# A change to a kernel

A Trainium2 kernel in Tile for eight cores. Each change is traced through the code before it is run; then its result is given, and at the end why.

## The inputs

From the reference program:

~~~python
kernel_name = 'mk_macaron_d1_jaxref_r8_3f96a9'
~~~

The reference program's inputs, by name, type and shape, before any split over the cores:

~~~text
L0_attn_x: bfloat16 [2, 1024, 128]
L0_attn_W_in: bfloat16 [128, 128]
L0_attn_W_k: bfloat16 [256, 128]
L0_attn_W_v: bfloat16 [256, 128]
L0_attn_W_q: bfloat16 [256, 128]
L0_attn_W_beta: bfloat16 [256, 128]
L0_attn_b_beta: bfloat16 [8, 32]
L0_attn_W_out: bfloat16 [128, 256]
L0_ffn_centroids: bfloat16 [64, 128]
L0_ffn_expert_biases: bfloat16 [64]
L0_ffn_Ws_up: bfloat16 [128, 64]
L0_ffn_Ws_down: bfloat16 [64, 128]
L0_ffn_W_up: bfloat16 [64, 128, 64]
L0_ffn_W_down: bfloat16 [64, 64, 128]
~~~

## The kernel

This version passes the check below.

~~~python
import contextlib
from concourse import mybir
import concourse.bass as bass
from concourse.masks import make_identity
F32 = mybir.dt.float32
BF = mybir.dt.bfloat16
AF = mybir.ActivationFunctionType
OP = mybir.AluOpType
AX = mybir.AxisListType
D = 128
E = 64
NP = E // 2
TOK = 256
HALO = 64
GS = 16
W = HALO - GS
DECAY = 0.85
L = 32
C = TOK // L
T = TOK + HALO
NS = W + L
SEAM = 1.5 * 2.0 ** -7
def input_shard_spec():
    return {}
class Ctx:
    pass
def load_consts(g):
    nc, cp = g.nc, g.cp
    ins = g.ins
    g.eps = cp.tile([128, 1], F32, name="eps")
    nc.vector.memset(g.eps[:], 1e-5)
    g.junk = cp.tile([128, 1], F32, name="junk")
    g.identf = cp.tile([128, 128], F32, name="identf")
    make_identity(nc, g.identf[:])
    g.ident = cp.tile([128, 128], BF, name="ident")
    nc.vector.tensor_copy(g.ident[:], g.identf[:])
    preload(g, AF.Sqrt, g.eps)
def preload(g, func, after):
    g.nc.scalar.activation(g.junk[:1], after[:1, :1], func, scale=0.0)
def load_weights(g):
    nc, cp, ins = g.nc, g.cp, g.ins
    g.wup = cp.tile([128, E, 64], BF, name="wup")
    g.wdn = cp.tile([128, 2, NP // 2, D], BF, name="wdn")
    g.cent = cp.tile([64, D], BF, name="cent")
    g.brep = cp.tile([128, E], BF, name="brep")
    g.wsup = cp.tile([128, 128], BF, name="wsup")
    g.wsdn = cp.tile([128, D], BF, name="wsdn")
    def up(eng, lo, hi):
        eng.dma_start(out=g.wup[:, lo:hi, :], in_=ins["L0_ffn_W_up"][lo:hi, :, :].rearrange("e d f -> d e f"))
    def down(eng, a, lo, hi):
        src = ins["L0_ffn_W_down"][32 * a:32 * a + 32, :, :].rearrange("e (i r) d -> (e i) r d", i=4)
        eng.dma_start(out=g.wdn[:, a, lo:hi, :], in_=src[:, lo:hi, :])
    nc.gpsimd.memset(g.wsup[:, 64:], 0.0)
    nc.gpsimd.memset(g.wsdn[64:], 0.0)
    nc.scalar.dma_start(out=g.cent[:], in_=ins["L0_ffn_centroids"][:, :])
    nc.scalar.dma_start(out=g.brep[:], in_=ins["L0_ffn_expert_biases"][:].unsqueeze(0).to_broadcast([128, E]))
    nc.scalar.dma_start(out=g.wsup[:, :64], in_=ins["L0_ffn_Ws_up"][:, :])
    up(nc.scalar, 0, 8)
    nc.gpsimd.dma_start(out=g.wsdn[:64], in_=ins["L0_ffn_Ws_down"][:, :])
    up(nc.sync, 8, 20)
    up(nc.sync, 20, 32)
    for r in (0, 8):
        down(nc.sync, 0, r, r + 8)
    up(nc.sync, 32, 48)
    up(nc.sync, 48, 64)
    for r in (0, 8):
        down(nc.sync, 1, r, r + 8)
def load_attention_weights(g):
    nc, cp, ins = g.nc, g.cp, g.ins
    g.wnat = {}
    for n, ch in (("W_in", 1), ("W_k", 2), ("W_q", 2), ("W_v", 2), ("W_beta", 2)):
        t = cp.tile([128, ch, D], BF, name="nat_" + n)
        nc.sync.dma_start(out=t[:], in_=ins["L0_attn_" + n][:, :].rearrange("(c p) d -> p c d", p=128))
        g.wnat[n] = t
    g.wonat = cp.tile([128, 256], BF, name="nat_wo")
    nc.sync.dma_start(out=g.wonat[:], in_=ins["L0_attn_W_out"][:, :])
    g.bb = cp.tile([1, 256], BF, name="bb")
    nc.sync.dma_start(out=g.bb[:], in_=ins["L0_attn_b_beta"][:, :].rearrange("h n -> (h n)").unsqueeze(0))
def build_consts(g):
    nc, cp = g.nc, g.cp
    t = g.irep0 = cp.tile([128, 32], F32, name="irep0")
    nc.vector.tensor_reduce(t[:], g.identf[:].rearrange("p (u i) -> p i u", u=4), axis=AX.X, op=OP.add)
    g.irep = cp.tile([128, 4, 32], BF, name="irep")
    nc.vector.tensor_copy(g.irep[:], t[:].unsqueeze(1).to_broadcast([128, 4, 32]))
def build_masks(g):
    nc, cp = g.nc, g.cp
    t2 = cp.tile([128, 4], F32, name="cmask0")
    nc.vector.tensor_reduce(t2[:], g.identf[:].rearrange("p (a c x) -> p c a x", a=4, c=4), axis=AX.XY, op=OP.add)
    g.cmask = cp.tile([128, 4, 32], BF, name="cmask")
    nc.vector.tensor_copy(g.cmask[:], t2[:].unsqueeze(2).to_broadcast([128, 4, 32]))
def build_key_masks(g):
    nc, cp = g.nc, g.cp
    g.ksc = cp.tile([128, 1], F32, name="ksc")
    nc.vector.tensor_reduce(g.ksc[:], g.identf[:].rearrange("p (b x) -> p b x", x=8)[:, :, 0:4], axis=AX.XY, op=OP.add,
                            negate=True)
    g.kmask = cp.tile([128, 4, 32], BF, name="kmask")
    nc.vector.tensor_scalar(g.kmask[:], g.cmask[:], g.ksc[:], None, op0=OP.mult)
def build_rest(g):
    nc, cp = g.nc, g.cp
    g.bones = cp.tile([128, 128], BF, name="bones")
    nc.gpsimd.memset(g.bones[:], 0.0)
    for u in range(4):
        nc.gpsimd.memset(g.bones[32 * u:32 * u + 32, 32 * u:32 * u + 32], 1.0)
    g.bonesf = cp.tile([128, 128], F32, name="bonesf")
    nc.gpsimd.tensor_copy(g.bonesf[:], g.bones[:])
    g.onesf = cp.tile([128, 128], F32, name="onesf")
    nc.gpsimd.memset(g.onesf[:], 1.0)
    g.ones = cp.tile([1, 128], BF, name="ones")
    nc.gpsimd.memset(g.ones[:], 1.0)
    hmt = cp.tile([128, 8], F32, name="hmt")
    nc.gpsimd.memset(hmt[:], 1.0)
    nc.gpsimd.memset(hmt[:, 0:8:4], 0.0)
    g.hm = cp.tile([128, 1], F32, name="hm")
    pv = nc.gpsimd.partition_id()
    nc.gpsimd.tensor_copy(g.hm[:], hmt[:, bass.ds(pv, 1)])
    rk = cp.tile([128, 32], F32, name="rk")
    for i in range(32):
        nc.gpsimd.memset(rk[:, i:i + 1], -DECAY ** (GS - 1 - i) if i < GS else 0.0)
    nc.gpsimd.tensor_tensor(rk[:], rk[:], g.irep0[:], op=OP.mult)
    g.rk = rk
def build_weights(g):
    g.gw = g.cp.tile([128, 1], F32, name="gw")
    g.nc.vector.tensor_reduce(g.gw[:], g.rk[:], axis=AX.X, op=OP.add)
def alloc_scan(g):
    nc, cp = g.nc, g.cp
    NB, G = T // L, C // 2
    def zeroed(shape, name, eng):
        t = cp.tile(shape, BF, name=name)
        dims = "abcde"[:len(shape) - 1]
        eng.memset(t[:].rearrange("p %s -> p (%s)" % (" ".join(dims), " ".join(dims))).bitcast(F32), 0.0)
        return t
    g.KQ = zeroed([128, L, NB, 2, 8], "KQ", nc.gpsimd)
    g.VT = zeroed([128, L, NB, 2, 8], "VT", nc.gpsimd)
    g.DR = [[zeroed([128, 128], "DR%d_%d" % (q, k), nc.gpsimd) for k in range(3)] for q in range(G)]
    g.DH = [zeroed([128, L + 1, 128], "DH%d" % q, nc.gpsimd) for q in range(G)]
    g.xstart = [cp.tile([128, 128], BF, name="xst%d" % q) for q in range(G)]
    g.xend = [cp.tile([128, 128], BF, name="xen%d" % q) for q in range(G)]
def transpose_weight(g, bank, n):
    src = g.wnat[n]
    ch = src.shape[1]
    t = g.wT[n] = g.cp.tile([128, ch * 128], BF, name="T_" + n)
    p = bank(BF)
    for c in range(ch):
        g.nc.tensor.transpose(p[:, c * 128:c * 128 + 128], src[:, c, :], g.ident[:])
    yield 1
    g.nc.vector.tensor_copy(t[:], p[:, :ch * 128])
def transpose_w_out(g, bank):
    nc, cp = g.nc, g.cp
    wrep = cp.tile([128, 4, 2, 2, 32], BF, name="wrep")
    g.worep = cp.tile([128, 4, D], BF, name="worep")
    for c in range(2):
        yield 1
        nc.vector.tensor_copy(wrep[:, :, c], g.wonat[:].rearrange("p (h u i) -> p u h i", h=2, u=4))
        yield 1
    for h in range(0, 4, 2):
        p = bank(BF)
        for k in range(2):
            nc.tensor.transpose(p[:, k * 128:k * 128 + 128], wrep[:, h + k].rearrange("p c h i -> p (c h i)"), g.ident[:])
        yield 1
        nc.vector.tensor_copy(g.worep[:, h:h + 2, :].rearrange("p h d -> p (h d)"), p[:, :256])
        yield 1
def later(fn, *args):
    yield 1
    fn(*args)
def ln_stats(g, sb, xt, sizes):
    nc = g.nc
    k = len(sizes)
    mv = sb.tile([128, k, 2], F32, name="ln_mv", tag="ln_mv", bufs=1)
    rs = sb.tile([128, k], F32, name="ln_rs", tag="ln_rs", bufs=1)
    if min(sizes) < 128:
        nc.vector.memset(mv[:], 1.0)
    sts = [sb.tile([128, 6], F32, name="ln_st") for _ in sizes]
    for i, n in enumerate(sizes):
        nc.vector.bn_stats(sts[i][:n], xt[i][:n])
    for i, n in enumerate(sizes):
        nc.vector.bn_aggr(mv[:n, i, :], sts[i][:n])
    nc.scalar.activation(rs[:], mv[:, :, 1], AF.Sqrt, bias=g.eps[:])
    preload(g, AF.Silu, rs)
    ri = sb.tile([128, k], F32, name="ln_ri", tag="ln_ri", bufs=1)
    nc.vector.reciprocal(ri[:], rs[:])
    return mv, ri
def layernorm(g, sb, xt, sizes, outs):
    mv, ri = ln_stats(g, sb, xt, sizes)
    for i, n in enumerate(sizes):
        g.nc.vector.tensor_scalar(outs[i][:n], xt[i][:n], mv[:n, i, 0:1], ri[:n, i:i + 1], op0=OP.subtract, op1=OP.mult)
def ffn(g, src, dst, sizes, tagp, then=None, mid={}, ph_bufs=2, ahead=4, warm=0, ordered=False):
    nc, tc = g.nc, g.tc
    offs = [sum(sizes[:i]) for i in range(len(sizes))]
    tiles = list(enumerate(sizes))
    TT = sum(sizes)
    wide = len(sizes) > 2
    with tc.sbuf_pool(name=tagp + "sb", bufs=1) as sb1, tc.sbuf_pool(name=tagp + "wk", bufs=3) as sb, \
            tc.psum_pool(name=tagp + "py", bufs=1) as py, tc.psum_pool(name=tagp + "pw", bufs=1) as pw, \
            tc.psum_pool(name=tagp + "ph", bufs=ph_bufs) as p1, \
            contextlib.nullcontext() if ordered else tc.manual_schedule(engines={
                mybir.EngineType.PE, mybir.EngineType.DVE, mybir.EngineType.Activation}):
        def bank(dt=F32):
            return pw.tile([128, 512 if dt == F32 else 1024], dt, name="wb", tag="wb", bufs=3)
        if wide:
            yT = py.tile([128, TT], F32, name="yT")
        else:
            ys = [py.tile([128, D], F32, name="y%d" % i) for i in range(len(sizes))]
        def junk(n):
            for _ in range(n):
                nc.tensor.matmul((yT if wide else ys[0])[:, :128], lhsT=g.ident[:], rhs=g.ident[:], start=True, stop=True)
        xdt, idt = (BF, g.ident) if wide else (F32, g.identf)
        xT = sb1.tile([128, TT], F32, name="xT")
        xnT = sb1.tile([128, TT], BF, name="xnT")
        cwT = sb1.tile([128, 2, TT], BF, name="cwT")
        s2 = sb1.tile([128, len(sizes)], F32, name="s2")
        nc.vector.memset(s2[:], 1.0)
        pt = bank(xdt)
        for i, n in tiles:
            nc.tensor.transpose(pt[:, offs[i]:offs[i] + n], src[i][:n], idt[:n, :n])
        nc.scalar.copy(xT[:], pt[:, :TT])
        pa = bank()
        for i, n in tiles:
            nc.tensor.matmul(pa[:n, E * i:E * i + E], lhsT=xT[:, offs[i]:offs[i] + n], rhs=g.centT[:], start=True, stop=True)
        junk(warm)
        mv, ri = ln_stats(g, sb, src, sizes)
        xns = [sb1.tile([128, D], BF, name="xn%d" % i) for i in range(len(sizes))]
        for i, n in tiles:
            nc.vector.tensor_scalar(xns[i][:n], src[i][:n], mv[:n, i, 0:1], ri[:n, i:i + 1], op0=OP.subtract, op1=OP.mult)
        hri = sb1.tile([128, len(sizes)], F32, name="hri")
        nc.vector.tensor_scalar(hri[:], ri[:], 0.5, None, op0=OP.mult)
        pt = bank(BF)
        for i, n in tiles:
            nc.tensor.transpose(pt[:, offs[i]:offs[i] + n], xns[i][:n], g.ident[:n, :n])
        nc.scalar.copy(xnT[:], pt[:, :TT])
        bis, ths = [], []
        for i, n in tiles:
            bi = sb.tile([128, E], F32, name="bi")
            nc.vector.scalar_tensor_tensor(bi[:n], pa[:n, E * i:E * i + E], ri[:n, i:i + 1], g.brep[:n], op0=OP.mult, op1=OP.add)
            bis.append(bi)
        for i, n in tiles:
            th = sb.tile([128, E], F32, name="th")
            nc.scalar.activation(th[:n], pa[:n, E * i:E * i + E], AF.Tanh, scale=hri[:n, i:i + 1])
            ths.append(th)
        m8s, rps, mks, w2s = ([sb.tile([128, k], F32, name=nm) for _ in sizes]
                              for nm, k in (("m8", 8), ("rp", E), ("mk", E), ("w2", E)))
        for i, n in tiles:
            nc.vector.max(m8s[i][:n], bis[i][:n])
        for i, n in tiles:
            nc.vector.match_replace(out=rps[i][:n], in_to_replace=m8s[i][:n], in_values=bis[i][:n], imm_value=-3.0e38)
        for i, n in tiles:
            nc.vector.tensor_tensor(mks[i][:n], rps[i][:n], bis[i][:n], op=OP.not_equal)
        for i, n in tiles:
            nc.vector.scalar_tensor_tensor(w2s[i][:n], ths[i][:n], 1.0, mks[i][:n], op0=OP.add, op1=OP.mult, accum_out=s2[:n, i:i + 1])
        r2 = sb.tile([128, len(sizes)], F32, name="r2", bufs=1)
        nc.vector.tensor_scalar(r2[:], s2[:], 2e-8, None, op0=OP.add)
        nc.vector.reciprocal(r2[:], r2[:])
        def expert_weights(a, wait=False):
            cws = []
            if wait:
                yield 1
            for i, n in tiles:
                cw = sb.tile([128, 32, 4], BF, name="cw")
                nc.vector.tensor_scalar(cw[:n], w2s[i][:n, 32 * a:32 * a + 32].unsqueeze(2).to_broadcast([n, 32, 4]),
                                        r2[:n, i:i + 1], None, op0=OP.mult)
                cws.append(cw)
            yield 1
            pc = bank(BF)
            for i, n in tiles:
                nc.tensor.transpose(pc[:, offs[i]:offs[i] + n], cws[i][:n].rearrange("p e i -> p (e i)"), g.ident[:n, :n])
            yield 1
            nc.vector.tensor_copy(cwT[:, a, :], pc[:, :TT])
        def down(w, hw, start, stop):
            if wide:
                nc.tensor.matmul(yT[:], lhsT=w, rhs=hw, start=start, stop=stop)
            else:
                for i, n in tiles:
                    nc.tensor.matmul(ys[i][:n], lhsT=hw[:, offs[i]:offs[i] + n], rhs=w, start=start, stop=stop)
        groups = list(range(-2, NP, 2))
        hs = {}
        def first(p):
            ph = p1.tile([128, 2, 512 if wide else TT], F32, name="ph", tag="ph")
            k = 1 if p < 0 else 2
            for c in range(k):
                a, r = divmod(p + c, NP // 2)
                w = g.wsup[:] if p < 0 else g.wup[:, 32 * a:32 * a + 32, :].rearrange("d e (i r) -> d (e i) r", i=4)[:, :, r]
                nc.tensor.matmul(ph[:, c, :TT], lhsT=w, rhs=xnT[:], start=True, stop=True)
            h = hs[p] = sb1.tile([128, k, TT], BF, name="h%d" % p)
            nc.scalar.activation(h[:], ph[:, :k, :TT], AF.Silu)
        def second(p):
            if p < 0:
                down(g.wsdn[:], hs[p][:, 0], True, False)
                return
            a, r = divmod(p, NP // 2)
            hw = sb.tile([128, 2, TT], BF, name="hw")
            nc.vector.tensor_tensor(hw[:], hs[p][:], cwT[:, a, :].unsqueeze(1).to_broadcast([128, 2, TT]), op=OP.mult)
            for c in range(2):
                down(g.wdn[:, a, r + c, :], hw[:, c], False, p + c == NP - 1)
        side = []
        for k in range(len(groups) + ahead):
            if k in mid:
                side.append(mid[k](bank))
            if k == ahead + 2:
                side.append(expert_weights(1, True))
            if k < len(groups):
                first(groups[k])
            if k == ahead - 1:
                for _ in expert_weights(0):
                    pass
            side = [x for x in side if next(x, None) is not None]
            if k >= ahead:
                second(groups[k - ahead])
            side = [x for x in side if next(x, None) is not None]
        if then:
            preload(g, then, hs[groups[-1]][:, 0])
        if wide:
            ysb = sb1.tile([128, TT], F32, name="ysb")
            nc.vector.tensor_copy(ysb[:], yT[:])
            ys = [bank()[:, :D] for _ in sizes]
            for i, n in tiles:
                nc.tensor.transpose(ys[i][:n], ysb[:, offs[i]:offs[i] + n], g.identf[:])
        for i, n in tiles:
            nc.vector.scalar_tensor_tensor(dst[i][:n], ys[i][:n], 0.5, src[i][:n], op0=OP.mult, op1=OP.add)
def warm_up(g, bank, n):
    for _ in range(n):
        g.nc.tensor.matmul(bank[:], lhsT=g.ident[:], rhs=g.wup[:, 0:8, :].rearrange("p e f -> p (e f)"), start=True, stop=True)
def attention(g, xt, sizes):
    nc, tc = g.nc, g.tc
    offs = [sum(sizes[:i]) for i in range(len(sizes))]
    NB = T // L
    G = C // 2
    with tc.sbuf_pool(name="at", bufs=1) as a1, tc.sbuf_pool(name="atw", bufs=2) as aw:
        KQ, VT, DH, DR = g.KQ, g.VT, g.DH, g.DR
        brep = a1.tile([128, L, NB, 64], BF, name="betarep")
        KN2 = a1.tile([128, NS, 128], BF, name="KN2")
        xnT = a1.tile([128, T], BF, name="axnT")
        xpT = a1.tile([128, 1 + T + L - 1], BF, name="axpT")
        xps = a1.tile([128, L, NB], BF, name="axps")
        nc.gpsimd.memset(xpT[:], 0.0)
        xp = xpT[:, 1:1 + T]
        bd = nc.dram_tensor("beta_d", [4, T, 64], BF)
        AHEAD = 8
        def window(t, s):
            b, r = divmod(s, L)
            return t[:, r, b:b + C, :, :].rearrange("p c h x -> p (c h x)")
        with tc.psum_pool(name="ap0", bufs=8) as p0:
            def bank(dt=F32):
                return p0.tile([128, 512 if dt == F32 else 1024], dt, name="bk", tag="bk")
            xns = [aw.tile([128, D], BF, name="axn%d" % i, bufs=1) for i in range(len(sizes))]
            layernorm(g, aw, xt, sizes, xns)
            px = bank()
            for i, n in enumerate(sizes):
                o = offs[i]
                pt = bank(BF)
                nc.tensor.transpose(pt[:, :n], xns[i][:n], g.ident[:n, :n])
                nc.vector.tensor_copy(xnT[:, o:o + n] if i == 0 else xnT[:, HALO + i - 1:T:2], pt[:, :n])
            nc.tensor.matmul(px[:, :T], lhsT=g.wT["W_in"][:], rhs=xnT[:], start=True, stop=True)
            nc.scalar.activation(xp[:, :HALO], px[:, :HALO], AF.Silu, scale=g.hm[:])
            nc.scalar.activation(xp[:, HALO:], px[:, HALO:T], AF.Silu)
            nc.vector.tensor_copy(xps[:].rearrange("p s b -> p b s"), xpT[:, 1 + GS:1 + GS + T].rearrange("p (b s) -> p b s", s=L))
            cs = [slice(hh * 128, hh * 128 + 128) for hh in range(2)]
            ss = aw.tile([128, 3, 8], F32, name="ss", bufs=1)
            nc.gpsimd.memset(ss[:], 1.0)
            order = tc.manual_schedule(engines={mybir.EngineType.PE, mybir.EngineType.DVE, mybir.EngineType.Activation,
                                                mybir.EngineType.Pool})
            order.__enter__()
            pk = [bank() for _ in sizes]
            kt = [aw.tile([128, 256], BF, name="kt%d" % i, bufs=1) for i in range(len(sizes))]
            for i, n in enumerate(sizes):
                nc.tensor.matmul(pk[i][:n, :256], lhsT=xp[:, offs[i]:offs[i] + n], rhs=g.wT["W_k"][:], start=True, stop=True)
                sq = aw.tile([128, 256], F32, name="sq", bufs=3)
                nc.scalar.activation(sq[:n], pk[i][:n, :256], AF.Square)
                nc.vector.tensor_reduce(ss[:n, i, :], sq[:n].rearrange("p (h j) -> p h j", h=8), axis=AX.X, op=OP.add)
            preload(g, AF.Sqrt, sq)
            rn = aw.tile([128, 3, 8], F32, name="rn", bufs=1)
            nc.scalar.activation(rn[:], ss[:], AF.Sqrt)
            preload(g, AF.Silu, rn[:, 0])
            def blocks(dst, src, eng, us=range(4)):
                for u in us:
                    r = slice(32 * u, 32 * u + 32)
                    eng(dst(u)[r].rearrange("p s b -> p b s"), src[r].rearrange("p (b s) -> p b s", s=L))
            act, dve, pool = nc.scalar.copy, nc.vector.tensor_copy, nc.gpsimd.tensor_copy
            pvs = []
            for hh in range(2):
                pv = bank()
                nc.tensor.matmul(pv[:, :T], lhsT=g.wT["W_v"][:, cs[hh]], rhs=xpT[:, 1 + GS:1 + GS + T], start=True, stop=True)
                pvs.append(pv[:, :T])
            xf = xps[:].rearrange("p s b -> p (s b)")
            pbs = []
            for o in range(0, T, 128):
                n = min(128, T - o)
                pb = bank()
                nc.tensor.matmul(pb[:n, :256], lhsT=g.ones[:, :n], rhs=g.bb[:], start=True, stop=False)
                nc.tensor.matmul(pb[:n, :256], lhsT=xf[:, o:o + n], rhs=g.wT["W_beta"][:], start=False, stop=True)
                pbs.append((o, n, pb))
            def v_blocks(hh, eng, us):
                blocks(lambda u: VT[:, :, :, hh, u], pvs[hh], eng, us)
            vs = aw.tile([128, T], BF, name="vs", bufs=1)
            nc.vector.tensor_copy(vs[:], pvs[0])
            blocks(lambda u: VT[:, :, :, 0, u], vs[:], pool)
            v_blocks(1, dve, (0,))
            ra = aw.tile([128, 3, 8], F32, name="ra", bufs=1)
            nc.vector.tensor_scalar(ra[:], rn[:], -1.0, -1e-6, op0=OP.mult, op1=OP.add)
            nc.vector.reciprocal(ra[:], ra[:])
            for i, n in enumerate(sizes):
                nc.vector.tensor_tensor(kt[i][:n].rearrange("p (h j) -> p h j", h=8), pk[i][:n, :256].rearrange("p (h j) -> p h j", h=8),
                                        ra[:n, i, :].unsqueeze(2).to_broadcast([n, 8, 32]), op=OP.mult)
            pkT = [bank(BF) for _ in range(2)]
            for hh in range(2):
                nc.tensor.transpose(pkT[hh][:, T:T + GS], DR[0][0][:GS, :], g.ident[:GS, :GS])
            for i, n in enumerate(sizes):
                for hh in range(2):
                    nc.tensor.transpose(pkT[hh][:, offs[i]:offs[i] + n], kt[i][:n, cs[hh]], g.ident[:n, :n])
            for o, n, pb in pbs:
                tb = aw.tile([128, 256], F32, name="tb", bufs=3)
                nc.scalar.activation(tb[:n], pb[:n, :256], AF.Tanh, scale=0.5)
                bt = aw.tile([128, 4, 2, 32], BF, name="bt", bufs=3)
                nc.vector.tensor_scalar(bt[:n].rearrange("p u h i -> p h u i"), tb[:n].rearrange("p (h u i) -> p h u i", h=2, u=4),
                                        0.5, 0.5, op0=OP.mult, op1=OP.add)
                nc.sync.dma_start(out=bd[:, o:o + n, :].rearrange("u t x -> t u x"), in_=bt[:n].rearrange("p u h i -> p u (h i)"))
                bl = brep[:].rearrange("p s b x -> p (s b) x")
                for lo, hi in ((0, 10), (10, 40), (40, 128)) if o == 0 else ((o, o + n),):
                    src = bd[:, lo:hi, :].rearrange("u t x -> u (t x)").unsqueeze(1).to_broadcast([4, 32, (hi - lo) * 64])
                    nc.sync.dma_start(out=bl[:, lo:hi, :].rearrange("p t x -> p (t x)"), in_=src)
            pgv = []
            for i, n in enumerate(sizes):
                pv = bank()
                nc.tensor.matmul(pv[:n, :256], lhsT=xp[:, offs[i]:offs[i] + n], rhs=g.wT["W_v"][:], start=True, stop=True)
                pgv.append(pv)
            v_blocks(1, act, (3,))
            gv = []
            for i, n in enumerate(sizes):
                t = aw.tile([128, 256], BF, name="gv%d" % i, bufs=1)
                nc.scalar.activation(t[:n], pgv[i][:n, :256], AF.Copy, scale=g.gw[:n])
                gv.append(t)
            for hh in range(2):
                blocks(lambda u: KQ[:, :, :, hh, u], pkT[hh][:, GS:GS + T], dve)
            pkf = bank()
            for hh in range(2):
                pq = bank()
                nc.tensor.matmul(pq[:, :T], lhsT=g.wT["W_q"][:, cs[hh]], rhs=xpT[:, GS:GS + T], start=True, stop=True)
                blocks(lambda u: KQ[:, :, :, hh, 4 + u], pq[:, :T], act)
            v_blocks(1, dve, (1, 2))
            X0 = a1.tile([128, G, 2, 2, 32], BF, name="X0")
            X = [X0[:, q].rearrange("p c h i -> p (c h i)") for q in range(G)]
            warm_up(g, pkf, 3)
            for row, cs_ in enumerate(((0, 2, 6), (1, 3, 7), (4,), (5,))):
                pg = bank()
                for k, c in enumerate(cs_):
                    tok = L * c
                    i = 0 if tok < HALO else 1 + (tok - HALO) // 128
                    r = slice(tok - offs[i], tok - offs[i] + 32)
                    for h in range(8):
                        hh, u = divmod(h, 4)
                        nc.tensor.matmul(pg[32 * u:32 * u + 32, 64 * k + 32 * hh:64 * k + 32 * hh + 32], lhsT=kt[i][r, 32 * h:32 * h + 32],
                                         rhs=gv[i][r, 32 * h:32 * h + 32], start=True, stop=True)
                for k, n in ((0, 2), (2, 1)) if len(cs_) == 3 else ((0, 1),):
                    q, cl = divmod(cs_[k], 2)
                    nc.scalar.copy(X0[:, q:q + n, cl].rearrange("p q h i -> p q (h i)"),
                                   pg[:, 64 * k:64 * (k + n)].rearrange("p (q x) -> p q x", q=n))
            warm_up(g, pkf, 3)
            pkn = pkf[:].bitcast(BF)
            for s in range(AHEAD):
                nc.tensor.transpose(pkn[:, s * 128:s * 128 + 128], window(KQ, s), g.ident[:])
            for s, n, eng in ((0, 4, dve), (4, 4, dve)):
                eng(KN2[:, s:s + n, :].rearrange("p s x -> p (s x)"), pkn[:, s * 128:(s + n) * 128])
            order.__exit__(None, None, None)
        cell = a1.tile([128, 2, 4, C, L], BF, name="cell")
        xstart, xend = g.xstart, g.xend
        with tc.psum_pool(name="pu", bufs=1) as pu, tc.psum_pool(name="pr", bufs=3) as pr, \
                tc.psum_pool(name="pm", bufs=1) as pm, tc.sbuf_pool(name="xs", bufs=2) as xs:
            def kn_transpose(s0, n):
                pk = pm.tile([128, n, 128], BF, name="pkn", tag="pm")
                for s in range(s0, s0 + n):
                    nc.tensor.transpose(pk[:, s - s0, :], window(KQ, s), g.ident[:])
                return s0, n, pk
            def kn_evacuate(s0, n, pk):
                if s0 < W:
                    nc.scalar.copy(KN2[:, s0:s0 + n, :], pk[:])
                else:
                    nc.scalar.activation(KN2[:, s0:s0 + n, :], pk[:], AF.Copy, scale=g.ksc[:])
            def cell_tile():
                return pm.tile([128, 8, C, 2, 4], F32, name="pto", tag="pm")
            def cell_mm(pt, s0, lo, hi):
                for s in range(s0 + lo, s0 + hi):
                    for q in range(G):
                        idq = g.ident[:, 32 * q:32 * q + 32].rearrange("p (a x) -> p a x", x=8)[:, :, 4:8]
                        nc.tensor.matmul(pt[:, s - s0, 2 * q:2 * q + 2].rearrange("p c h u -> p (c h u)"),
                                         lhsT=DH[q][:, s + 1, :], rhs=idq, start=True, stop=True)
            def cell_act(s0, n, pt):
                sil = aw.tile([128, n, C, 2, 4], BF, name="sil")
                nc.scalar.activation(sil[:].rearrange("p s c h u -> p (s c h u)"), pt[:].rearrange("p s c h u -> p (s c h u)"), AF.Silu)
                for hh in range(2):
                    nc.vector.tensor_tensor(cell[:, hh, :, :, s0:s0 + n].rearrange("p u c s -> p s c u"),
                                            pt[:, :, :, hh, :], sil[:, :, :, hh, :], op=OP.mult)
            cells, done = {}, (0, 0)
            Rt, bst, dlt = {}, {}, {}
            def v_mm(s, q):
                R = pr.tile([128, 128], F32, name="R", tag="R")
                Rt[s, q] = R
                if s < NS:
                    nc.tensor.matmul(R[:], lhsT=window(VT, s), rhs=g.irep[:].rearrange("p c i -> p (c i)"),
                                     start=True, stop=False)
            def front(s, q):
                rows = slice(32 * q, 32 * q + 32)
                R = Rt.pop((s, q))
                nc.tensor.matmul(R[:], lhsT=window(KQ, s), rhs=X[q], start=s == NS, stop=True)
                if s < NS:
                    bs = xs.tile([128, 2, 64], BF, name="bs%d" % q)
                    b, r = divmod(s, L)
                    (nc.gpsimd if q % 2 == 0 else nc.vector).tensor_tensor(
                        bs[:], X[q].rearrange("p (c x) -> p c x", c=2), brep[:, r, b + 2 * q:b + 2 * q + 2, :], op=OP.mult)
                    bst[s, q] = bs
                dl = DH[q][:, s - W, :] if s >= W else DR[q][s % 3][:]
                nc.vector.tensor_tensor(dl[rows], R[rows, :], (g.cmask if s >= W else g.kmask)[rows].rearrange("p c i -> p (c i)"), op=OP.mult)
                dlt[s, q] = dl
            Ut = {}
            def back_b(s, q):
                if s == NS:
                    return
                bs = bst.pop((s, q))
                U = pu.tile([128, 128], F32, name="U%d" % q)
                nc.tensor.matmul(U[:], lhsT=g.ident[:], rhs=bs[:].rearrange("p c x -> p (c x)"), start=True, stop=False)
                Ut[s, q] = U
            def back(s, q):
                dl = dlt.pop((s, q))
                if s == NS:
                    return
                U = Ut.pop((s, q))
                nc.tensor.matmul(U[:], lhsT=KN2[:, s, :], rhs=dl, start=False, stop=True)
                xn = xstart[q] if s == W - 1 else xend[q] if s == NS - 1 else xs.tile([128, 128], BF, name="X%d" % q)
                nc.scalar.activation(xn[:], U[:], AF.Tanh)
                X[q] = xn[:]
            ticks = [(s, q) for s in range(NS + 1) for q in range(G)]
            with tc.manual_schedule(engines={mybir.EngineType.PE, mybir.EngineType.DVE, mybir.EngineType.Activation,
                                             mybir.EngineType.Pool}):
                v_mm(*ticks[0])
                for n in range(len(ticks) + 2):
                    q = n % G
                    prev = ticks[n - 2] if n >= 2 else None
                    if q == 0 and n < len(ticks):
                        front(*ticks[n])
                    if prev:
                        back_b(*prev)
                    kn = q == 3 and n // G + AHEAD < NS
                    if kn:
                        kn = kn_transpose(n // G + AHEAD, 1)
                    if prev and q >= 2:
                        back(*prev)
                    if kn:
                        kn_evacuate(*kn)
                    if q > 0 and n < len(ticks):
                        front(*ticks[n])
                    if prev and q < 2:
                        back(*prev)
                    if n + 1 < len(ticks):
                        v_mm(*ticks[n + 1])
                    m = n - G * (NS - AHEAD + 1)
                    if m >= 0 and m % 2 == 0:
                        blk, part = divmod(m // 2, 8)
                        if 8 * blk + part + W < n // G - 1:
                            if part == 0:
                                cells[blk] = cell_tile()
                            cell_mm(cells[blk], 8 * blk, part, part + 1)
                            done = blk, part + 1
                            if part == 7:
                                cell_act(8 * blk, 8, cells[blk])
            blk, part = done
            while blk < L // 8:
                if part == 0:
                    cells[blk] = cell_tile()
                if part < 8:
                    cell_mm(cells[blk], 8 * blk, part, 8)
                    cell_act(8 * blk, 8, cells[blk])
                blk, part = blk + 1, 0
        with tc.psum_pool(name="pyo", bufs=1) as pyo:
            for tt in range(2):
                yo = pyo.tile([128, D], F32, name="yo%d" % tt)
                for h in range(8):
                    hh, u = divmod(h, 4)
                    nc.tensor.matmul(yo[:], lhsT=cell[:, hh, u].rearrange("p c s -> p (c s)")[:, tt:TOK:2],
                                     rhs=g.worep[:, u, :], start=h == 0, stop=h == 7)
                nc.vector.tensor_tensor(xt[1 + tt][:], xt[1 + tt][:], yo[:], op=OP.add)
def seam_errors(g, ends):
    nc, sb = g.nc, g.cp
    gp = nc.gpsimd
    end = sb.tile([128, 8, 64], F32, name="end")
    dif = sb.tile([128, 8, 64], F32, name="dif")
    pp = gp.partition_id()
    for q in range(4):
        n = 2 if q < 3 else 1
        gp.tensor_copy(end[:, 2 * q + 1:2 * q + 1 + n, :].rearrange("p a f -> p (a f)"), g.xend[q][:, :64 * n])
    gp.tensor_scalar(end[:, 0], ends[:, bass.ds((pp + 7) % 8, 1), :].rearrange("p a f -> p (a f)"), g.hm[:], None, op0=OP.mult)
    for q in range(4):
        gp.tensor_tensor(dif[:, 2 * q:2 * q + 2].rearrange("p a f -> p (a f)"), g.xstart[q][:],
                         end[:, 2 * q:2 * q + 2].rearrange("p a f -> p (a f)"), op=OP.subtract)
    gp.tensor_tensor(dif[:], dif[:], dif[:], op=OP.mult)
    gp.tensor_scalar(end[:], end[:], SEAM, None, op0=OP.mult)
    gp.tensor_tensor(end[:], end[:], end[:], op=OP.mult)
    gp.tensor_tensor(dif[:], dif[:], end[:], op=OP.subtract)
    v = dif[:].rearrange("p c (h i) -> p (c h) i", h=2)
    k = 16
    while k:
        gp.tensor_tensor(v[:, :, 0:k], v[:, :, 0:k], v[:, :, k:2 * k], op=OP.add)
        k //= 2
    return v[:, :, 0]
def seam_flag(g, bank, dsum, flag):
    nc, sb = g.nc, g.cp
    pe = bank()
    nc.tensor.matmul(pe[:, :16], lhsT=g.bonesf[:], rhs=dsum, start=True, stop=True)
    yield 1
    worst = sb.tile([128, 1], F32, name="worst")
    nc.vector.tensor_reduce(worst[:], pe[:, :16], axis=AX.X, op=OP.max)
    over = sb.tile([128, 1], F32, name="over")
    nc.vector.tensor_scalar(over[:], worst[:], 0.0, None, op0=OP.is_gt)
    yield 1
    pe = bank()
    nc.tensor.matmul(pe[:, :1], lhsT=g.onesf[:], rhs=over[:], start=True, stop=True)
    yield 1
    nc.vector.tensor_scalar(flag, pe[:, :1], 0.5, None, op0=OP.is_gt)
def sequential(g, of):
    nc, tc, ins = g.nc, g.tc, g.ins
    NT, H = 2048, 256
    xf = ins["L0_attn_x"][:, :, :].rearrange("b t d -> (b t) d")
    x1d = nc.dram_tensor("x1_d", [NT, D], F32)
    kqd = nc.dram_tensor("kq_d", [NT, 2, H], F32)
    with tc.sbuf_pool(name="sqs", bufs=1) as sp:
        vb = sp.tile([128, 2, 2, NT], F32, name="vb")
        sqT = sp.tile([128, 2, NT], F32, name="sqT")
        S = sp.tile([128, 4, 32], F32, name="S")
        woT = sp.tile([128, 2, D], F32, name="woT")
        bbc = sp.tile([128, 2], F32, name="bbc")
        wof = sp.tile([128, 256], F32, name="wof")
        nc.vector.tensor_copy(wof[:], g.wonat[:])
        with tc.psum_pool(name="sq0", bufs=2) as ps:
            for hh in range(2):
                p = ps.tile([128, 128], F32, name="pwo")
                nc.tensor.transpose(p[:], wof[:, hh * 128:hh * 128 + 128], g.identf[:])
                nc.vector.tensor_copy(woT[:, hh, :], p[:])
                pb = ps.tile([128, 1], F32, name="pbb")
                nc.tensor.matmul(pb[:], lhsT=g.bb[:, hh * 128:hh * 128 + 128], rhs=g.ones[:, :1], start=True, stop=True)
                nc.vector.tensor_scalar(bbc[:, hh:hh + 1], pb[:], 0.5, None, op0=OP.mult)
        def load(sb, src, r, dt):
            ts = []
            for i in range(2):
                t = sb.tile([128, D], F32, name="lx%d" % i)
                if dt == F32:
                    nc.sync.dma_start(out=t[:], in_=src[bass.ds(r * 256 + 128 * i, 128), :])
                else:
                    b = sb.tile([128, D], dt, name="lb%d" % i)
                    nc.sync.dma_start(out=b[:], in_=src[bass.ds(r * 256 + 128 * i, 128), :])
                    nc.vector.tensor_copy(t[:], b[:])
                ts.append(t)
            return ts
        with tc.For_i(0, 8, 1) as r, tc.sbuf_pool(name="sq1", bufs=1) as sb:
            xt = load(sb, xf, r, BF)
            ffn(g, xt, xt, [128, 128], "s1")
            for i in range(2):
                nc.sync.dma_start(out=x1d[bass.ds(r * 256 + 128 * i, 128), :], in_=xt[i][:])
            xns = [sb.tile([128, D], BF, name="sxn%d" % i) for i in range(2)]
            layernorm(g, sb, xt, [128, 128], xns)
            xnT = sb.tile([128, 256], BF, name="sxnT")
            xpT = sb.tile([128, 256], BF, name="sxpT")
            with tc.psum_pool(name="sq1p", bufs=1) as ps:
                for i in range(2):
                    pt = ps.tile([128, 128], BF, name="spt")
                    nc.tensor.transpose(pt[:], xns[i][:], g.ident[:])
                    nc.vector.tensor_copy(xnT[:, 128 * i:128 * i + 128], pt[:])
                px = ps.tile([128, 256], F32, name="spx")
                nc.tensor.matmul(px[:], lhsT=g.wT["W_in"][:], rhs=xnT[:], start=True, stop=True)
                nc.scalar.activation(xpT[:], px[:], AF.Silu)
                for hh in range(2):
                    cs = slice(hh * 128, hh * 128 + 128)
                    pv = ps.tile([128, 256], F32, name="spv")
                    nc.tensor.matmul(pv[:], lhsT=g.wT["W_v"][:, cs], rhs=xpT[:], start=True, stop=True)
                    nc.vector.tensor_copy(vb[:, 0, hh, bass.ds(r * 256, 256)], pv[:])
                    pb = ps.tile([128, 256], F32, name="spb")
                    nc.tensor.matmul(pb[:], lhsT=g.wT["W_beta"][:, cs], rhs=xpT[:], start=True, stop=True)
                    th = sb.tile([128, 256], F32, name="sth%d" % hh)
                    nc.scalar.activation(th[:], pb[:], AF.Tanh, scale=0.5, bias=bbc[:, hh:hh + 1])
                    nc.vector.tensor_scalar(vb[:, 1, hh, bass.ds(r * 256, 256)], th[:], 0.5, 0.5, op0=OP.mult, op1=OP.add)
                for i in range(2):
                    kq = sb.tile([128, 2, H], F32, name="skq%d" % i)
                    pk = ps.tile([128, 256], F32, name="spk")
                    nc.tensor.matmul(pk[:], lhsT=xpT[:, 128 * i:128 * i + 128], rhs=g.wT["W_k"][:], start=True, stop=True)
                    ksq = sb.tile([128, 256], F32, name="sksq%d" % i)
                    nc.scalar.activation(ksq[:], pk[:], AF.Square)
                    nr = sb.tile([128, 8], F32, name="snr%d" % i)
                    nc.vector.tensor_reduce(nr[:], ksq[:].rearrange("p (h j) -> p h j", h=8), axis=AX.X, op=OP.add)
                    nc.scalar.activation(nr[:], nr[:], AF.Sqrt)
                    nc.vector.tensor_scalar(nr[:], nr[:], 1e-6, None, op0=OP.add)
                    nc.vector.reciprocal(nr[:], nr[:])
                    nc.vector.tensor_tensor(kq[:, 0, :].rearrange("p (u h j) -> p h u j", u=4, h=2),
                                            pk[:].rearrange("p (h u j) -> p h u j", u=4, h=2),
                                            nr[:].rearrange("p (h u) -> p h u", h=2).unsqueeze(3).to_broadcast([128, 2, 4, 32]), op=OP.mult)
                    pq = ps.tile([128, 256], F32, name="spq")
                    nc.tensor.matmul(pq[:], lhsT=xpT[:, 128 * i:128 * i + 128], rhs=g.wT["W_q"][:], start=True, stop=True)
                    nc.vector.tensor_copy(kq[:, 1, :].rearrange("p (u h j) -> p h u j", u=4, h=2),
                                          pq[:].rearrange("p (h u j) -> p h u j", u=4, h=2))
                    nc.sync.dma_start(out=kqd[bass.ds(r * 256 + 128 * i, 128), :, :], in_=kq[:])
        nc.vector.memset(S[:], 0.0)
        TB = 16
        with tc.For_i(0, 1024, TB) as t0, tc.sbuf_pool(name="sq2", bufs=1) as sb, tc.sbuf_pool(name="sq3", bufs=2) as wk:
            KQ = sb.tile([128, 2, TB, 2, 2, 32], F32, name="sKQ")
            for u in range(4):
                for b in range(2):
                    for w in range(2):
                        src = kqd[bass.ds(t0 + b * 1024, TB), w, :].rearrange("t (u x) -> t u x", u=4)[:, u, :]
                        nc.sync.dma_start(out=KQ[32 * u:32 * u + 32, b, :, w].rearrange("p t h j -> p t (h j)"),
                                          in_=src.unsqueeze(0).to_broadcast([32, TB, 64]))
            vbl = sb.tile([128, 2, TB, 2, 2], F32, name="vbl")
            for w in range(2):
                for b in range(2):
                    for hh in range(2):
                        nc.vector.tensor_copy(vbl[:, w, :, b, hh], vb[:, w, hh, bass.ds(t0 + b * 1024, TB)])
            sq = sb.tile([128, TB, 4], F32, name="ssq")
            for t in range(TB):
                kn, q = (KQ[:, :, t, w, :, :] for w in range(2))
                v, be = (vbl[:, w, t, :, :].rearrange("p b h -> p (b h)") for w in range(2))
                m = wk.tile([128, 4, 32], F32, name="sm")
                m4 = m[:].rearrange("p (b h) j -> p b h j", b=2)
                S4 = S[:].rearrange("p (b h) j -> p b h j", b=2)
                nc.vector.tensor_tensor(m4, S4, kn, op=OP.mult)
                dl = wk.tile([128, 4], F32, name="sdl")
                nc.vector.tensor_reduce(dl[:], m[:], axis=AX.X, op=OP.add)
                nc.vector.tensor_tensor(dl[:], v, dl[:], op=OP.subtract)
                nc.vector.tensor_tensor(m4, kn, dl[:].rearrange("p (b h) -> p b h", b=2).unsqueeze(3).to_broadcast([128, 2, 2, 32]), op=OP.mult)
                nc.vector.tensor_tensor(S[:], S[:], be.unsqueeze(2).to_broadcast([128, 4, 32]), op=OP.mult)
                nc.vector.tensor_tensor(S[:], S[:], m[:], op=OP.add)
                nc.scalar.activation(S[:], S[:], AF.Tanh)
                m2 = wk.tile([128, 4, 32], F32, name="sm2")
                nc.vector.tensor_tensor(m2[:].rearrange("p (b h) j -> p b h j", b=2), S4, q, op=OP.mult)
                nc.vector.tensor_reduce(sq[:, t, :], m2[:], axis=AX.X, op=OP.add)
            for b in range(2):
                for hh in range(2):
                    nc.vector.tensor_copy(sqT[:, hh, bass.ds(t0 + b * 1024, TB)], sq[:, :, 2 * b + hh])
        with tc.For_i(0, 8, 1) as r, tc.sbuf_pool(name="sq4", bufs=1) as sb:
            xt = load(sb, x1d, r, F32)
            ce = sb.tile([128, 2, 256], F32, name="sce")
            for hh in range(2):
                nc.scalar.activation(ce[:, hh, :], sqT[:, hh, bass.ds(r * 256, 256)], AF.Silu)
                nc.vector.tensor_tensor(ce[:, hh, :], ce[:, hh, :], sqT[:, hh, bass.ds(r * 256, 256)], op=OP.mult)
            with tc.psum_pool(name="sq4p", bufs=1) as ps:
                for i in range(2):
                    yo = ps.tile([128, D], F32, name="syo%d" % i)
                    for hh in range(2):
                        nc.tensor.matmul(yo[:], lhsT=ce[:, hh, 128 * i:128 * i + 128], rhs=woT[:, hh, :], start=hh == 0, stop=hh == 1)
                    nc.vector.tensor_tensor(xt[i][:], xt[i][:], yo[:], op=OP.add)
            ffn(g, xt, xt, [128, 128], "s2")
            for i in range(2):
                o = sb.tile([128, D], BF, name="so%d" % i)
                nc.vector.tensor_copy(o[:], xt[i][:])
                nc.sync.dma_start(out=of[bass.ds(r * 256 + 128 * i, 128), :], in_=o[:])
def kernel(tc, ins, outs):
    nc = tc.nc
    g = Ctx()
    g.nc, g.tc, g.ins = nc, tc, ins
    out = outs[0]
    with tc.sbuf_pool(name="const", bufs=1) as cp:
        g.cp = cp
        pid = nc.sync.partition_id()
        xf = ins["L0_attn_x"][:, :, :].rearrange("b t d -> (b t) d")
        xb0 = cp.tile([128, D], BF, name="xb0")
        xb1 = cp.tile([128, 2, D], BF, name="xb1")
        xb = [xb0[:], xb1[:, 0, :], xb1[:, 1, :]]
        hoff = ((pid + 7) % 8) * TOK + TOK - HALO
        nc.sync.dma_start(out=xb1[:], in_=xf[bass.ds(pid * 256, 256), :].rearrange("(p t) d -> p t d", t=2))
        nc.sync.dma_start(out=xb0[:HALO], in_=xf[bass.ds(hoff, HALO), :])
        order = tc.manual_schedule(engines={mybir.EngineType.PE, mybir.EngineType.DVE, mybir.EngineType.Activation,
                                            mybir.EngineType.Pool})
        order.__enter__()
        load_consts(g)
        load_weights(g)
        sizes = [HALO, 128, 128]
        xt = [cp.tile([128, D], F32, name="xt%d" % i) for i in range(3)]
        g.centT = cp.tile([128, E], F32, name="centT")
        with tc.psum_pool(name="pw", bufs=1) as ps:
            cm = cp.tile([64, 1], F32, name="cm")
            nc.vector.tensor_reduce(cm[:], g.cent[:], axis=AX.X, op=OP.add, negate=True)
            centc = cp.tile([64, D], F32, name="centc")
            nc.vector.tensor_scalar(cm[:], cm[:], 1.0 / D, None, op0=OP.mult)
            nc.vector.tensor_scalar(centc[:], g.cent[:], cm[:], None, op0=OP.add)
            pcn = ps.tile([128, 64], F32, name="pcn", tag="tr")
            pj = ps.tile([128, 128], F32, name="pj")
            for _ in range(12):
                nc.tensor.matmul(pj[:], lhsT=g.ident[:], rhs=g.ident[:], start=True, stop=True)
            nc.tensor.transpose(pcn[:], centc[:], g.identf[:64, :64])
            nc.scalar.copy(g.centT[:], pcn[:])
        load_attention_weights(g)
        g.wT = {}
        mid = {5: lambda bank: later(build_consts, g), 6: lambda bank: later(build_masks, g),
               7: lambda bank: later(build_key_masks, g), 8: lambda bank: later(build_rest, g),
               9: lambda bank: later(alloc_scan, g), 18: lambda bank: later(build_weights, g),
               16: lambda bank: transpose_w_out(g, bank)}
        for k, n in zip((11, 12, 13, 14, 15), ("W_in", "W_k", "W_q", "W_v", "W_beta")):
            mid[k] = lambda bank, n=n: transpose_weight(g, bank, n)
        ffn(g, xb, xt, sizes, "f1", AF.Sqrt, mid, warm=4, ordered=True)
        order.__exit__(None, None, None)
        attention(g, xt, sizes)
        every = cp.tile([128, 8, 2 * D + 8], BF, name="every")
        ends = cp.tile([128, 8, 64], BF, name="ends")
        with tc.collective(replica_groups=[list(range(8))], shared_outs=[every[:], ends[:]], sems=2) as cc:
            recv, recv2 = cc.sems
            cc.remote_dma_broadcast_einops(ends[:], g.xend[3][:, 64:], remote_sem=recv2, repeat="R p f -> S p R f")
            mine = cp.tile([128, 2 * D + 8], BF, name="mine")
            nc.gpsimd.memset(mine[:, 2 * D:], 0.0)
            cc.wait_inc(recv2, 16, acquire=[ends[:]])
            dsum = seam_errors(g, ends)
            ffn(g, xt[1:], [mine[:, i * D:(i + 1) * D] for i in range(2)], sizes[1:], "f2",
                mid={13: lambda bank: seam_flag(g, bank, dsum, mine[:, 2 * D:2 * D + 1])}, ph_bufs=3, ahead=5, warm=10)
            cc.remote_dma_broadcast_einops(every[:], mine[:], remote_sem=recv, repeat="R p f -> S p R f")
            cc.wait_inc(recv, 16, acquire=[every[:]])
        of = out[:, :, :].rearrange("b t d -> (b t) d")
        nc.sync.dma_start(out=of.rearrange("(r p t) d -> p r (t d)", r=8, t=2), in_=every[:, :, :2 * D])
        redo = cp.tile([1, 1], mybir.dt.int32, name="redo")
        nc.vector.tensor_reduce(redo[:], every[:1, :, 2 * D:2 * D + 1], axis=AX.XY, op=OP.max)
        with tc.If(nc.values_load(redo[:], min_val=0, max_val=1) > 0):
            sequential(g, of)
~~~

## The check

Each version is built for the chip and then run in the instruction-level simulator with its race detector on. The run must end, and the outputs must be finite and agree with the reference within bounds. A version can fail by a data race, a semaphore race, a deadlock, NaN or inf, wrong values, a read of memory that it has not written, or a refusal by the build. The simulator fills memory that was never written with NaN and refuses most reads of bytes that still belong to an earlier tile. Tile gives a tile its slot at its first write; tiles of one tag take their slots in the order in which the code first writes them, while other ready work may be reordered; a deadlock over slots is found when the kernel is built. The race detector takes semaphore waits and drains, with what follows from them, as order. Queue order serves between TensorE's matmuls and transposes, except in the row-tile case below; on another engine it does not order a compute instruction's write after an earlier compute instruction's read, whatever the distance. It also counts as data races, when nothing orders them, two engines on one PSUM bank and 32-partition quadrant, reads included; two matmuls from different row tiles of one tiling mode into one bank and quadrant; and two Pool instructions in which different Q7 cores both read or both write the same 16 partitions, the cores being counted from each operand's start partition. A wait on an engine's compute instruction covers its earlier compute instructions. Most reads of SBUF or PSUM bytes last written under another tensor's name are refused, padding included.

## Change 1, to the kernel above

~~~diff
--- before.py
+++ after.py
@@ -473,8 +473,8 @@
                     nc.scalar.copy(KN2[:, s0:s0 + n, :], pk[:])
                 else:
                     nc.scalar.activation(KN2[:, s0:s0 + n, :], pk[:], AF.Copy, scale=g.ksc[:])
-            def cell_tile():
-                return pm.tile([128, 8, C, 2, 4], F32, name="pto", tag="pm")
+            def cell_tile(pool=pm):
+                return pool.tile([128, 8, C, 2, 4], F32, name="pto", tag="pm")
             def cell_mm(pt, s0, lo, hi):
                 for s in range(s0 + lo, s0 + hi):
                     for q in range(G):
@@ -482,7 +482,7 @@
                         nc.tensor.matmul(pt[:, s - s0, 2 * q:2 * q + 2].rearrange("p c h u -> p (c h u)"),
                                          lhsT=DH[q][:, s + 1, :], rhs=idq, start=True, stop=True)
             def cell_act(s0, n, pt):
-                sil = aw.tile([128, n, C, 2, 4], BF, name="sil")
+                sil = g.sil = aw.tile([128, n, C, 2, 4], BF, name="sil")
                 nc.scalar.activation(sil[:].rearrange("p s c h u -> p (s c h u)"), pt[:].rearrange("p s c h u -> p (s c h u)"), AF.Silu)
                 for hh in range(2):
                     nc.vector.tensor_tensor(cell[:, hh, :, :, s0:s0 + n].rearrange("p u c s -> p s c u"),
@@ -557,16 +557,20 @@
                                 cells[blk] = cell_tile()
                             cell_mm(cells[blk], 8 * blk, part, part + 1)
                             done = blk, part + 1
-                            if part == 7:
-                                cell_act(8 * blk, 8, cells[blk])
-            blk, part = done
-            while blk < L // 8:
-                if part == 0:
-                    cells[blk] = cell_tile()
-                if part < 8:
-                    cell_mm(cells[blk], 8 * blk, part, 8)
-                    cell_act(8 * blk, 8, cells[blk])
-                blk, part = blk + 1, 0
+                            if part == 7 and n + G < len(ticks):
+                                cell_act(8 * blk, 8, cells.pop(blk))
+                blk, part = done
+                if blk in cells:
+                    if part < 8:
+                        cell_mm(cells[blk], 8 * blk, part, 8)
+                    cell_act(8 * blk, 8, cells.pop(blk))
+        with tc.psum_pool(name="pc", bufs=3) as pc, \
+                tc.manual_schedule(engines={mybir.EngineType.PE, mybir.EngineType.DVE, mybir.EngineType.Activation}):
+            for blk in range(blk + 1, L // 8):
+                pt = cell_tile(pc)
+                cell_mm(pt, 8 * blk, 0, 8)
+                cell_act(8 * blk, 8, pt)
+            preload(g, AF.Sqrt, g.sil[:, 0, 0, 0])
         with tc.psum_pool(name="pyo", bufs=1) as pyo:
             for tt in range(2):
                 yo = pyo.tile([128, D], F32, name="yo%d" % tt)
~~~

### Trace

1. The diff, hunk by hunk.
 - `cell_tile(pool=pm)`: the pool becomes a parameter. Tile shape `[128, 8, C, 2, 4]` F32, name "pto", tag "pm".
 - `sil = g.sil = aw.tile(...)`: the last `sil` tile is kept under `g.sil`.
 - In the tick loop, `cell_act` gains the guard `n + G < len(ticks)` and takes its tile with `cells.pop(blk)`.
 - The tail `while` over the remaining blocks is replaced, inside the manual schedule, by one `if blk in cells:` for the block in `done`.
 - A new pool "pc" (3 bufs) and a new manual schedule hold a `for blk in range(blk + 1, L // 8)` loop, then `preload(g, AF.Sqrt, g.sil[:, 0, 0, 0])`.
 - Buffers touched: the single PSUM slot of tag "pm", three "pc" slots, `cell` in pool `a1`, `sil` in `aw`, `g.junk`.

2. Constants. `W = 64 - 16 = 48`, `L = 32`, `C = 256 // 32 = 8`, `NS = 80`, `G = 4`, `AHEAD = 8`. `ticks` has 81 * 4 = 324 entries and the loop runs `n` from 0 to 325. `m = n - G * (NS - AHEAD + 1) = n - 4 * 73 = n - 292`. Block work happens at `n = 292, 294, ..., 324`.

3. `cell_tile`. The default `pm` is bound when the `def` executes, inside the `with` that opens `pm`, so the name exists. One tile is 8 * 8 * 2 * 4 * 4 = 2048 bytes per partition, one bank. Three "pc" slots take three banks after `pu`, `pr` and `pm` have closed. Space closes.

4. First trip of the block code: `n = 292`, `m // 2 = 0`, block 0, part 0. The condition is `0 + 0 + 48 < 73 - 1`, true. The last kn tile in tag "pm" is the one with `n // G + 8 = 79`, so `n = 287`; its evacuation is issued at that same tick. The slot passes on to block 0.

5. Block 0 ends at `n = 306`: `m // 2 = 7`, part 7. The guard is `306 + 4 < 324`, true, so `cell_act(0, 8, cells.pop(0))` runs. It writes `cell[:, hh, :, :, 0:8]` for both `hh`. Block 0 is complete.

6. Middle trip: block 1 starts at `n = 308` (`m = 16`, `m // 2 = 8`) with a fresh "pm" tile, whose first write waits for block 0's readers. Parts go 0 to 7 at `n = 308, 310, ..., 322`. The condition at 322 is `8 + 7 + 48 = 63 < 80 - 1 = 79`, true, so part 7's matmuls are issued and `done = (1, 8)`.

7. Does block 1 get its `cell_act`? At `n = 322` the guard is `n + G < len(ticks)`: 326 < 324 is false. So the activation is skipped and `cells[1]` stays in the dictionary. If the loop had no further block tick, `done = (1, 8)` would lead the code after it to `if blk in cells`, with part 8, to `cell_act` of block 1. So the question is whether another block tick exists.

8. Last trip: `n = 324` is in `range(326)`. `m = 32` is even, `m // 2 = 16`, giving block 2, part 0. The condition is `16 + 0 + 48 = 64 < 81 - 1 = 80`, true. So `cells[2] = cell_tile()`, one part of matmuls is issued, and `done = (2, 1)`. `n = 325` has odd `m` and does nothing here.

9. After the loop: `blk, part = done` gives (2, 1). `2 in cells` is true, so parts 1 to 7 are computed and `cell_act(16, 8, cells.pop(2))` writes `cell[..., 16:24]`. Nothing looks at `cells[1]`. The following loop is `range(3, 4)`, one trip, writing `cell[..., 24:32]`. The columns written are therefore 0:8, 16:24 and 24:32. Columns 8:16 are written by no line: the only writer of `cell` is the `tensor_tensor` in `cell_act`, and it is never called with `s0 = 8`.

10. Does the second live "pm" tile deadlock? Block 2's first write needs block 1's slot, bufs=1. Block 1's tile has only TensorE matmuls as accessors, since its reader was dropped, and all were issued earlier on the same queue. Its release needs only those. No cycle follows; block 1's products in PSUM are simply overwritten.

11. Who reads the missing columns? `lhsT=cell[:, hh, u].rearrange("p c s -> p (c s)")[:, tt:TOK:2]` for all `h`. Flattened index is `32 * c + s`; with `tt = 0` it takes every even `s`, with `tt = 1` every odd one. So both `yo` tiles read `s` in 8:16 for every `c`, 64 of the 256 tokens. `cell` is a fresh tile of `a1`, and no memset covers it. Its bytes were either never written, hence NaN fill, or last written under another tensor's name from the closed "f1" pools, which the check refuses. Either way this is a read of memory that `cell` never received.

12. The remaining places, briefly. `g.sil[:, 0, 0, 0]` is `[128, 4]`, so `after[:1, :1]` is a legal `[1, 1]` BF16 SBUF operand, written by the last Silu of the pc loop before it. `g.junk` is F32. ScalarE may read it.

13. The pc loop: block 3 reads `DH[q][:, s + 1, :]` for `s` 24..31, index up to 32, inside `L + 1 = 33`. `dl` at `s = NS` writes index 32, at ticks 320 to 323, before the loop in program order. `pt` is read by ScalarE and VectorE after the matmuls, with Tile's semaphores and same-bank tracking ordering them. Nothing closes wrongly here.

14. Weighing. The certain fault is block 1's lost activation: it holds on every schedule, because it is decided by Python at trace time. Races and slot cycles were not found. The first place it is met is the output projection's matmul reading `cell` columns 8:16. Should the simulator let the NaN through, NaN would follow in `xt`; the unwritten read comes first. Forecast: the run is expected to fail on a read of unwritten or foreign bytes of `cell`.

Verdict before the run: it reads memory that it has not written, or goes out of bounds (chance of passing: 3 in 100).

### Result

The version read memory that it had not written, or went out of bounds.

~~~text
concourse.bass_interp.WorkerFailure: Worker process crashed during simulation: 1 (exit code 1), 2 (exit code 1), 3 (exit code 1), 4 (exit code 1), 5 (exit code 1), 6 (exit code 1), 7 (exit code 1), 8 (exit code 1)
Worker 1 raised RuntimeError: Attempt to read data for sbuf tensor cell_880 (id: 185) accessed memory that's partially uninitialized
(The other workers' errors are in this exception's `raised`, and on stderr.)
~~~

## Trying a fix

Steps 7 to 9 found this fault: `cell_880` (id 185), reported by worker 1, is `cell`, missing columns 8:16. The deferring guard assumes no later block starts, yet n = 324 opens block 2. Starting blocks needs the same bound, which keeps the deferral.

~~~diff
--- before.py
+++ after.py
@@ -553,5 +553,5 @@
                     if m >= 0 and m % 2 == 0:
                         blk, part = divmod(m // 2, 8)
-                        if 8 * blk + part + W < n // G - 1:
+                        if 8 * blk + part + W < n // G - 1 and (part or n + G < len(ticks)):
                             if part == 0:
                                 cells[blk] = cell_tile()
~~~

Block 2 no longer opens at n = 324, so `done` stays (1, 8) and block 1 gets its `cell_act`. The new pool then takes blocks 2 and 3, two tiles in three slots, and `cell` is written over 0:32. One pm tile is live at a time. The remaining risk is a second fault in the reused banks or the manual schedule, which the first run never cleared; Tile's releases should cover it. Chance of passing: 88 in 100.

The patched version passed the check.

The pass confirms that block 1's lost `cell_act` was the only fault the check met. The patched version was not run on a chip. The patch cures the fault: `cell_act` now covers all four blocks. It gives up block 2's early matmuls at n = 324, which move to the `pc` loop. Dropping `n + G < len(ticks)` from the `part == 7` line would also mend it, but lose the deferral. No run tested the preload alone.

## Why change 1 failed

The deciding rule is in the code: `cell_act` alone writes `cell`, so every block needs one call. The passing kernel made that call at every `part == 7`, and its `while` served whatever `done` left over. A chip would likely be harmed as well: stale bytes would enter 64 of 256 tokens (not run on a chip).

The trace in hindsight. The forecast was right, and for the real cause. Steps 7 to 9 decided it, and they hold when recounted. The result settles step 11's doubt between unwritten and foreign bytes: the message speaks of uninitialized memory. Step 10's slot question is settled in so far as the build finished and the simulator ran. The patched version's pass bears out steps 12 and 13 for the `pc` loop and the preload, as parts of the whole.

To carry over. When a change postpones a loop's last flush to code after the loop, run the remaining trips by hand and check that none opens a new item that overwrites the variable naming the postponed one.
